# A change to a kernel

A Trainium2 kernel in raw Bass. Each change is traced through the code before it is run; then its result is given, and at the end why.

## The inputs

From the reference program:

~~~python
kernel_name = 'mk_adaln_d1_jaxref_r8_2598e1'
~~~

The reference program's inputs, by name, type and shape:

~~~text
L0_attn_x: float32 [16, 256, 256]
L0_attn_w0: float32 [2, 128, 128]
L0_attn_w1: float32 [2, 128, 128]
L0_attn_w2: float32 [2, 128, 128]
L0_attn_W_qkv: float32 [256, 768]
L0_attn_W_lr: float32 [256, 6]
L0_attn_b_lr: float32 [6]
L0_attn_W_proj: float32 [256, 256]
L0_attn_onorm_w: float32 [128]
L0_ffn_gate_w: float32 [64, 256]
L0_ffn_w_gate: float32 [64, 176, 256]
L0_ffn_w_up: float32 [64, 176, 256]
L0_ffn_w_down: float32 [64, 256, 176]
L0_ffn_sh_gate: float32 [352, 256]
L0_ffn_sh_up: float32 [352, 256]
L0_ffn_sh_down: float32 [256, 352]
L0_c: float32 [16, 256]
L0_wmod: float32 [256, 1536]
~~~

## The kernel

This version passes the check below. Parts that the changes do not touch are left out, as marked.

~~~python
from contextlib import ExitStack
import numpy as np
import concourse.bass as bass
from concourse import mybir
F32 = mybir.dt.float32
BF16 = mybir.dt.bfloat16
I32 = mybir.dt.int32
ACT = mybir.ActivationFunctionType
ALU = mybir.AluOpType
AX_X = mybir.AxisListType.X
P = 128
B, L, D = 16, 256, 256
H, HD = 2, 128
KD = D // P
N = B * L
UPB = L // P
NLR = 3 * H
CH = 64
NC = L // CH
BG = 4
NG = B // BG
E, TOPK = 64, 6
F, FS = 176, 352
# ... lines 24 to 29 stand in the diff
BIG = float(1 << 17)
class PhaseSems:
    def __init__(self, nc):
        self.nc, self.taken = nc, []
    def __enter__(self):
        return self
    def take(self, name):
        self.taken.append(self.nc.alloc_semaphore(name))
        return self.taken[-1]
    def __exit__(self, *failed):
        if not failed[0]:
            self.nc.clear_and_free_semaphores(self.taken)
            self.nc.all_engine_barrier()
class Sig:
    def __init__(self, sems, name, per, step=1, ahead=False):
        self.sem = sems.take(name)
        self.per, self.step, self.off = per, step, per if ahead else 0
    def prefill(self, eng):
        eng.sem_inc(self.sem, self.off * self.step)
    def at(self, it, j):
        return (it * self.per + (self.off + j)) * self.step
    def before(self, it, j):
        return (it * self.per + (self.off - self.per + j)) * self.step
def make_identity(nc, pool, ident, done, value=1.0):
    pool.memset(ident, 0.0).then_inc(done, 1)
    pool.wait_ge(done, 1)
    pool.affine_select(out=ident, in_=ident, compare_op=ALU.not_equal, fill=value, base=0,
                       pattern=[[-1, P]], channel_multiplier=1).then_inc(done, 1)
def phase_modulation(nc, T):
    with ExitStack() as ctx:
        sems = ctx.enter_context(PhaseSems(nc))
        def sb(name, shape, dt=F32):
            return ctx.enter_context(nc.sbuf_tensor("m_" + name, shape, dt))
        def sem(name):
            return sems.take(name)
# ... lines 65 to 97 left out
            def step(ins):
                ins.then_inc(dve_done, 1)
                n[0] += 1
                v.wait_ge(dve_done, n[0])
# ... lines 102 to 117 left out
def phase_qkv(nc, T):
    with ExitStack() as ctx:
        sems = ctx.enter_context(PhaseSems(nc))
        def sb(name, shape, dt=F32):
            return ctx.enter_context(nc.sbuf_tensor("q_" + name, shape, dt))
        def ps(name, shape, dt=F32):
            return ctx.enter_context(nc.psum_tensor("q_" + name, shape, dt))
        def sig(name, per, step=1, ahead=False):
            return Sig(sems, "q_" + name, per, step, ahead)
        ident = sb("ident", [P, P])
# ... lines 128 to 138 left out
        hT = sb("hT", [P, UPB, KD, P])
        ex = sb("ex", [P, UPB, 3 * D])
# ... lines 141 to 149 left out
        psH = ps("psH", [P, UPB, KD, P])
        psQ = ps("psQ", [P, UPB, 1024])
        psT = ps("psT", [P, 1024])
        wload = sems.take("q_wload")
        id_done = sems.take("q_ident")
        consts = sems.take("q_consts")
        carrier = sems.take("q_carrier")
# ... lines 157 to 162 left out
        h1 = sig("h1", 1)
        hd = sig("h", 1)
# ... lines 165 to 179 left out
        freed = sig("freed", 1, ahead=True)
# ... lines 181 to 183 left out
        def _(sp):
            def load(b):
                sp.dma_start(x[:, :, :], xv[bass.ds(b, 1), :, :, :].rearrange("b p u d -> (b p) u d")).then_inc(x_in.sem, 16)
                for j, dst in ((1, scale1), (0, shift)):
                    src = T["mod"][bass.ds(b, 1), j, :].broadcast_to([P, D])
                    sp.dma_start(dst[:, :], src).then_inc(x_in.sem, 16)
# ... lines 190 to 194 left out
            with sp.Fori(0, B) as it:
                sp.wait_ge(xnd.sem, xnd.at(it, 2))
                sp.sem_inc(carrier, 1)
                sp.wait_ge(hd.sem, hd.at(it, 1))
                sp.sem_inc(carrier, 1)
                load((it + 1) % B)
                for u in range(UPB):
                    row = it * L + u * P
                    sp.wait_ge(qkd.sem, qkd.at(it, u + 1))
                    sp.dma_start(T["kv"][bass.ds(row, P), :], y[:, u, D:3 * D]).then_inc(out.sem, 16)
                    sp.wait_ge(zd.sem, zd.at(it, u + 1))
                    sp.dma_start(T["zlr"][bass.ds(row, P), :], zl[:, u, :]).then_inc(out.sem, 16)
                    sp.wait_ge(tTd.sem, tTd.at(it, u + 1))
                    sp.sem_inc(carrier, 1)
# ... lines 209 to 211 left out
                sp.sem_inc(freed.sem, 1)
            sp.wait_ge(x_in.sem, x_in.at(B, 3))
        @block.gpsimd
        def _(pool):
# ... lines 216 to 220 left out
            with pool.Fori(0, B) as it:
                pool.wait_ge(ag.sem, ag.at(it, 2))
                pool.tensor_tensor(rstd[:, :], aggr[:, :, 1], eps[:, 0:UPB], ALU.add).then_inc(lv.sem, 1)
# ... lines 224 to 326 left out
def phase_rates(nc, T):
    with ExitStack() as ctx:
        sems = ctx.enter_context(PhaseSems(nc))
# ... lines 330 to 354 left out
def phase_fast_weights(nc, T):
# ... lines 356 to 358 left out
    with ExitStack() as ctx:
        sems = ctx.enter_context(PhaseSems(nc))
        def sb(name, shape, dt=F32):
            return ctx.enter_context(nc.sbuf_tensor("f_" + name, shape, dt))
        def sig(name, per, step=1, ahead=False):
            return Sig(sems, "f_" + name, per, step, ahead)
# ... lines 365 to 379 left out
        sg = sb("sg", [P, 2, D])
# ... lines 381 to 385 left out
        X = sb("X", [P, LOTS, Q, P], BF16)
# ... lines 387 to 414 left out
        firstsq, cleared = (sems.take("f_" + n) for n in ("firstsq", "cleared"))
        carrier = sems.take("f_carrier")
# ... lines 417 to 421 left out
        sgd = sig("sg", 1)
# ... lines 423 to 429 left out
        xd = sig("x", LOTS)
# ... lines 431 to 473 left out
        ofree = sig("ofree", 1, ahead=True)
# ... lines 475 to 520 left out
        def _(pe):
# ... lines 522 to 543 left out
            with pe.Fori(0, NG) as g:
                with pe.Fori(0, NC) as c:
# ... lines 546 to 589 left out
                    def poly(stage, m, a, ready, before, mine, done):
                        pe.wait_ge(ready.sem, ready.at(it, m + 1))
                        free_bank(it, m, before, mine)
                        dst = bank(stage, m)
# ... lines 594 to 765 left out
        def _(pool):
# ... lines 767 to 769 left out
            for n, (dst, value) in enumerate(((identb, 1.0), (identf, 1.0), (bc_hi, hi), (bc_lo, lo))):
                pool.memset(dst[:, :], 0.0).then_inc(cleared, 1)
                pool.wait_ge(cleared, n + 1)
                pool.affine_select(out=dst[:, :], in_=dst[:, :], compare_op=ALU.not_equal, fill=value, base=0,
                                   pattern=[[-1, P]], channel_multiplier=1).then_inc(consts, 1)
# ... lines 775 to 801 left out
def phase_project(nc, T):
    with ExitStack() as ctx:
        sems = ctx.enter_context(PhaseSems(nc))
        def sb(name, shape, dt=F32):
            return ctx.enter_context(nc.sbuf_tensor("p_" + name, shape, dt))
        def ps(name, shape, dt=F32):
            return ctx.enter_context(nc.psum_tensor("p_" + name, shape, dt))
        def sig(name, per, step=1, ahead=False):
            return Sig(sems, "p_" + name, per, step, ahead)
        KS = 3
        TAIL = FS - 2 * P
        ident = sb("ident", [P, P])
# ... lines 814 to 840 left out
        sgm = sb("sgm", [P, UPB, FS])
# ... lines 842 to 849 left out
        psD = ps("psD", [P, 512])
        wload, id_done, consts, scaled, carrier = (sems.take("p_" + n) for n in (
# ... lines 852 to 869 left out
        hd = sig("h", 1)
        htp = sig("htp", 1)
        htd = sig("ht", 1, ahead=True)
        gup = sig("gup", 2, ahead=True)
        lgd = sig("lg", 2)
        sgd = sig("sg", 2)
# ... lines 876 to 879 left out
        dp = sig("dp", 2)
        shd = sig("sh", 2, ahead=True)
        out = sig("out", 4, 16)
        freed = sig("freed", 1, ahead=True)
# ... lines 884 to 887 left out
        def _(sp):
            def load(b):
# ... lines 890 to 892 left out
                for j, dst in ((2, ga), (4, scale1), (3, shift)):
                    sp.dma_start(dst[:, :], T["mod"][bass.ds(b, 1), j, :].broadcast_to([P, D])).then_inc(in1.sem, 16)
            load(0)
            for dst, src in ((wproj, T["wproj"]), (wgate, T["gateT"]), (wsh[:, :, 0:FS], T["sgT"]), (wsh[:, :, FS:], T["suT"])):
                dst = dst if dst.shape[-1] == FS else dst[:, :, :]
                sp.dma_start(dst, src.rearrange("(k p) n -> p k n", p=P)).then_inc(wload, 16)
            sp.dma_start(wdn[:, 0:2, :], T["sdT"][0:2 * P, :].rearrange("(k p) n -> p k n", p=P)).then_inc(wload, 16)
            sp.dma_start(wdn[0:TAIL, 2, :], T["sdT"][2 * P:FS, :]).then_inc(wload, 16)
            sp.dma_start(onorm[:, :], T["onorm"].rearrange("(p a) -> p a", a=1)).then_inc(wload, 16)
            freed.prefill(sp)
            with sp.Fori(0, B) as it:
                sp.wait_ge(hd.sem, hd.at(it, 1))
                sp.sem_inc(carrier, 1)
# ... lines 906 to 909 left out
                sp.sem_inc(carrier, 1)
                sp.dma_start(rows("logits", it), lg[:, :, :]).then_inc(out.sem, 16)
                sp.wait_ge(shd.sem, shd.at(it, 2))
                sp.sem_inc(carrier, 1)
                sp.dma_start(rows("sh", it), sh[:, :, :]).then_inc(out.sem, 16)
                sp.wait_ge(out.sem, out.at(it, 4))
                sp.sem_inc(freed.sem, 1)
            sp.wait_ge(in1.sem, in1.at(B, 5))
        @block.gpsimd
        def _(pool):
# ... lines 920 to 924 left out
            with pool.Fori(0, B) as it:
                pool.wait_ge(ossd.sem, ossd.at(it, 1))
                pool.tensor_tensor(ors[:, :], oss[:, :], epsr[:, :], ALU.add).then_inc(or1.sem, 1)
# ... lines 928 to 930 left out
                pool.wait_ge(freed.sem, freed.before(it, 1))
                pool.tensor_tensor(x1[:, :, :], pg[:, :, :], x[:, :, :], ALU.add).then_inc(x1d.sem, 1)
                pool.wait_ge(ag.sem, ag.at(it, 2))
                pool.tensor_tensor(rstd[:, :], aggr[:, :, 1], eps[:, 0:UPB], ALU.add).then_inc(rs1.sem, 1)
# ... lines 935 to 940 left out
                pool.tensor_tensor(h2[:, :, :], xn[:, :, :], shift[:, :].unsqueeze(1).broadcast_to([P, UPB, D]),
                                   ALU.add).then_inc(hd.sem, 1)
        @block.tensor
        def _(pe):
# ... lines 945 to 947 left out
            pe.wait_ge(id_done, 2)
            pe.wait_ge(wload, 112)
            pe.wait_ge(scaled, 2)
            with pe.Fori(0, B) as it:
                pe.wait_ge(ond.sem, ond.at(it, 1))
                pe.wait_ge(htd.sem, htd.before(it, 1))
# ... lines 954 to 962 left out
                pe.wait_ge(hd.sem, hd.at(it, 1))
# ... lines 964 to 967 left out
                pe.wait_ge(htd.sem, htd.at(it, 1))
                for u in range(UPB):
# ... lines 970 to 976 left out
                    mm.then_inc(gup.sem, 1)
                for u in range(UPB):
# ... lines 979 to 989 left out
                    mm.then_inc(dp.sem, 1)
        @block.scalar
        def _(act):
# ... lines 993 to 996 left out
            with act.Fori(0, B) as it:
                act.wait_ge(otp.sem, otp.at(it, 1))
                act.activation(onT[:, :, :, :].rearrange("p u k t -> p (u k t)"),
                               psA[:, :, :, :].rearrange("p u k t -> p (u k t)"), ACT.Copy).then_inc(otd.sem, 1)
                act.wait_ge(htp.sem, htp.at(it, 1))
                act.wait_ge(gup.sem, gup.before(it, 2))
                act.activation(h2T[:, :, :, :].rearrange("p u k t -> p (u k t)"),
                               psA[:, :, :, :].rearrange("p u k t -> p (u k t)"), ACT.Copy).then_inc(htd.sem, 1)
                for u in range(UPB):
                    act.wait_ge(gup.sem, gup.at(it, u + 1))
                    act.activation(sgm[:, u, :], psG[:, 0:FS], ACT.Sigmoid).then_inc(sgd.sem, 1)
                for u in range(UPB):
                    act.wait_ge(hstp.sem, hstp.at(it, u + 1))
                    act.activation(hsT[:, u, 0:2, :].rearrange("p k t -> p (k t)"), psT[:, 0:2 * P], ACT.Copy)
                    act.activation(hsT[0:TAIL, u, 2, :], psT[0:TAIL, 2 * P:3 * P], ACT.Copy).then_inc(hstd.sem, 1)
                    act.wait_ge(dp.sem, dp.at(it, u + 1))
                    if u == 0:
                        act.wait_ge(freed.sem, freed.before(it, 1))
                    act.activation(sh[:, u, :], psD[:, 0:D], ACT.Copy).then_inc(shd.sem, 1)
        @block.vector
        def _(v):
# ... lines 1018 to 1022 left out
            with v.Fori(0, B) as it:
# ... lines 1024 to 1026 left out
                v.tensor_reduce(oss[:, :], osq[:, :, :].rearrange("p u (h d) -> p (u h) d", d=HD), AX_X, ALU.add).then_inc(ossd.sem, 1)
# ... lines 1028 to 1038 left out
                for u in range(UPB):
                    v.wait_ge(st.sem, st.at(it, u + 1))
                    v.sem_inc(carrier, 1)
                    v.bn_aggr(aggr[:, u, :], stats[:, u, :]).then_inc(ag.sem, 1)
                v.wait_ge(rs.sem, rs.at(it, 1))
                for u in range(UPB):
                    v.tensor_scalar(xn[:, u, :], x1[:, u, :], aggr[:, u, 0:1], rstd[:, u:u + 1],
                                    ALU.subtract, ALU.mult).then_inc(xnd.sem, 1)
                for u in range(UPB):
                    v.wait_ge(gup.sem, gup.at(it, u + 1))
                    if u == 0:
                        v.wait_ge(freed.sem, freed.before(it, 1))
                    v.tensor_copy(lg[:, u, :], psU[:, FS:FS + E]).then_inc(lgd.sem, 1)
                    v.wait_ge(sgd.sem, sgd.at(it, u + 1))
                    v.tensor_tensor(sgm[:, u, :], psG[:, 0:FS], sgm[:, u, :], ALU.mult).then_inc(h1d.sem, 1)
# ... lines 1054 to 1060 stand in the diff
        def sb(name, shape, dt=F32):
            return ctx.enter_context(nc.sbuf_tensor("t_" + name, shape, dt))
        lg = sb("lg", [P, TT, E])
        mx = sb("mx", [P, TT])
        p = sb("p", [P, TT, EP])
        rep = sb("rep", [P, TT, EP])
        top = sb("top", [P, TT, 8])
        tot = sb("tot", [P, TT])
        den = sb("den", [P, TT])
        M = sb("M", [P, TT, E])
        Mb = sb("Mb", [P, TT, E], BF16)
        Mc = sb("Mc", [P, TT, E], BF16)
        low = sb("low", [P, P], BF16)
        ones = sb("ones", [P, P], BF16)
        pos = sb("pos", [P, TT, E])
        ebase = sb("ebase", [P, E])
        wgt = sb("wgt", [P, TT, E])
        over = sb("over", [P, TT, E])
        key = sb("key", [P, TT, E])
        keys = sb("keys", [P, TT, 8])
# ... lines 1081 to 1094 stand in the diff
        def _(sp):
            sp.dma_start(lg[:, :, :], T["logits"].rearrange("(t p) e -> p t e", p=P)).then_inc(s_in, 16)
# ... lines 1097 to 1103 stand in the diff
            n = [0]
            def step(ins, name=None):
                ins.then_inc(s_v, 1)
                n[0] += 1
                if name:
                    marks[name] = n[0]
            def settle():
                v.wait_ge(s_v, n[0])
            v.memset(p[:, :, E:EP], -1.0)
            v.memset(Mc[:, 0, :], 0.0)
            step(v.memset(ones[:, :], 1.0))
            v.wait_ge(s_in, 16)
            step(v.tensor_reduce(mx[:, :], lg[:, :, :], AX_X, ALU.max))
            settle()
            step(v.tensor_tensor(lg[:, :, :], lg[:, :, :], mx[:, :].unsqueeze(2).broadcast_to([P, TT, E]), ALU.subtract), "sub")
            v.wait_ge(s_exp, 1)
            step(v.tensor_reduce(tot[:, :], p[:, :, 0:E], AX_X, ALU.add))
# ... lines 1121 to 1123 left out
            step(v.memset(top[:, :, TOPK:8], -1.0))
            step(v.tensor_reduce(den[:, :], top[:, :, 0:TOPK], AX_X, ALU.add))
            settle()
            for t in range(TT):
                step(v.match_replace(rep[:, t, :], top[:, t, :], p[:, t, :], -2.0))
            step(v.scalar_tensor_tensor(out=den[:, :], in0=tot[:, :], scalar=1e-20, in1=den[:, :], op0=ALU.mult, op1=ALU.add))
            settle()
            step(v.reciprocal(den[:, :], den[:, :]))
            step(v.tensor_scalar(M[:, :, :], rep[:, :, 0:E], -1.5, None, ALU.is_lt))
            settle()
            step(v.tensor_copy(Mb[:, :, :], M[:, :, :]))
            step(v.tensor_tensor(wgt[:, :, :], p[:, :, 0:E], M[:, :, :], ALU.mult))
            settle()
            step(v.tensor_tensor(wgt[:, :, :], wgt[:, :, :], den[:, :].unsqueeze(2).broadcast_to([P, TT, E]), ALU.mult))
            for t in range(1, TT):
                step(v.tensor_tensor(Mc[:, t, :], Mc[:, t - 1, :], Mb[:, t - 1, :], ALU.add))
                settle()
# ... lines 1141 to 1149 stand in the diff
            step(v.tensor_tensor(key[:, :, :], key[:, :, :], over[:, :, :], ALU.add))
            step(v.tensor_tensor(wgt[:, :, :], wgt[:, :, :], hit[:, :, :], ALU.mult))
            settle()
            step(v.tensor_tensor(key[:, :, :], key[:, :, :], M[:, :, :], ALU.mult))
            settle()
            for t in range(TT):
                step(v.max(keys[:, t, :], key[:, t, :]))
            settle()
            step(v.tensor_scalar(dest[:, :, :], keys[:, :, :], -1.0, None, ALU.add), "dest")
            for k in range(TOPK):
                step(v.tensor_tensor(hit[:, :, :], key[:, :, :], keys[:, :, k:k + 1].broadcast_to([P, TT, E]), ALU.is_equal))
                settle()
                step(v.tensor_tensor(hit[:, :, :], hit[:, :, :], wgt[:, :, :], ALU.mult))
                settle()
                step(v.tensor_reduce(wk[:, k, :], hit[:, :, :], AX_X, ALU.add))
# ... lines 1165 to 1170 stand in the diff
            act.preload_act_table_set("exp_and_others")
            act.wait_ge(s_v, marks["sub"])
            act.activation(p[:, :, 0:E], lg[:, :, :], ACT.Exp).then_inc(s_exp, 1)
        @block.tensor
        def _(pe):
            pe.wait_ge(s_low, 3)
            pe.wait_ge(s_v, marks["masks"])
            for c in range(4):
# ... lines 1179 to 1194 stand in the diff
            pool.memset(low[:, :], 1.0).then_inc(s_low, 1)
            pool.wait_ge(s_low, 2)
            pool.affine_select(out=low[:, :], in_=low[:, :], compare_op=ALU.is_gt, fill=0.0, base=0,
                               pattern=[[1, P]], channel_multiplier=-1).then_inc(s_low, 1)
            make_identity(nc, pool, ident[:, :], s_id)
            pool.wait_ge(s_pad, 16)
            pool.wait_ge(s_v, marks["dest"])
            for t in range(TT):
# ... lines 1203 to 1278 stand in the diff
            pool.memset(zero[:, :], 0).then_inc(cleared, 1)
# ... lines 1280 to 1382 stand in the diff
        def sb(name, shape, dt=F32):
            return ctx.enter_context(nc.sbuf_tensor("c_" + name, shape, dt))
        def sig(name, per, step=1, ahead=False):
            return Sig(sems, "c_" + name, per, step, ahead)
        idx = sb("idx", [P, UPB, 8], I32)
        zero = sb("zero", [P, 8], I32)
        g = [sb(f"g{i}", [P, TOPK, D]) for i in range(UPB)]
        x1 = sb("x1", [P, UPB, D])
        sh = sb("sh", [P, UPB, D])
        gb = sb("gb", [P, D])
        acc = sb("acc", [P, UPB, D])
        y = sb("y", [P, UPB, D])
        cleared, carrier = (sems.take("c_" + n) for n in ("cleared", "carrier"))
        l_in = sig("in", 3, 16)
        idxd = sig("idx", UPB)
        gi = [sig(f"gi{u}", TOPK, 16) for u in range(UPB)]
        accd = [sig(f"acc{u}", TOPK, ahead=True) for u in range(UPB)]
# ... lines 1400 to 1402 left out
        ofree = sig("ofree", 1, ahead=True)
# ... lines 1404 to 1407 left out
        def _(sp):
            ofree.prefill(sp)
            with sp.Fori(0, B) as it:
                sp.wait_ge(yd.sem, yd.before(it, 1))
                sp.sem_inc(carrier, 1)
                sp.dma_start(x1[:, :, :], rows("x1", it)).then_inc(l_in.sem, 16)
                sp.dma_start(sh[:, :, :], rows("sh", it)).then_inc(l_in.sem, 16)
                sp.dma_start(gb[:, :], T["mod"][bass.ds(it, 1), 5, :].broadcast_to([P, D])).then_inc(l_in.sem, 16)
                sp.wait_ge(yd.sem, yd.at(it, 1))
                sp.sem_inc(carrier, 1)
# ... lines 1418 to 1420 left out
                sp.sem_inc(ofree.sem, 1)
        @block.gpsimd
        def _(pool):
            pool.memset(zero[:, :], 0).then_inc(cleared, 1)
            for u in range(UPB):
                pool.memset(g[u][:, :, :], 0.0).then_inc(cleared, 1)
            pool.wait_ge(cleared, UPB + 1)
            with pool.Fori(0, B) as it:
                for u in range(UPB):
                    pool.wait_ge(accd[u].sem, accd[u].before(it, TOPK))
                    pool.tensor_tensor(idx[:, u, :], dest[:, bass.ds(it * UPB + u, 1), :].rearrange("p a b -> p (a b)"),
                                       zero[:, :], ALU.add).then_inc(idxd.sem, 1)
                    pool.wait_ge(idxd.sem, idxd.at(it, u + 1))
                    pool.sem_inc(carrier, 1)
# ... lines 1435 to 1441 stand in the diff
                accd[u].prefill(v)
            yd.prefill(v)
            with v.Fori(0, B) as it:
                v.wait_ge(l_in.sem, l_in.at(it, 3))
                v.wait_ge(yd.sem, yd.before(it, 1))
                for u in range(UPB):
                    v.wait_ge(gi[u].sem, gi[u].at(it, TOPK))
                for k in range(TOPK):
                    for u in range(UPB):
                        w = wk[:, k, bass.ds(it * UPB + u, 1)]
                        if k:
                            v.wait_ge(accd[u].sem, accd[u].at(it, k))
                        v.scalar_tensor_tensor(out=acc[:, u, :], in0=g[u][:, k, :], scalar=w,
                                               in1=(acc if k else sh)[:, u, :], op0=ALU.mult, op1=ALU.add).then_inc(accd[u].sem, 1)
                for u in range(UPB):
                    v.wait_ge(accd[u].sem, accd[u].at(it, TOPK))
                v.tensor_tensor(acc[:, :, :], acc[:, :, :], gb[:, :].unsqueeze(1).broadcast_to([P, UPB, D]), ALU.mult).then_inc(m1.sem, 1)
                v.wait_ge(m1.sem, m1.at(it, 1))
                v.wait_ge(ofree.sem, ofree.before(it, 1))
                v.tensor_tensor(y[:, :, :], acc[:, :, :], x1[:, :, :], ALU.add).then_inc(yd.sem, 1)
SCRATCH_KIND = "Internal"
# ... lines 1463 to 1469 stand in the diff
    phase_rates(nc, T)
    phase_fast_weights(nc, T)
    phase_project(nc, T)
# ... lines 1473 to 1481 stand in the diff
        ("wqkv", "L0_attn_W_qkv", None), ("wlr", "L0_attn_W_lr", None), ("blr", "L0_attn_b_lr", None),
        ("wproj", "L0_attn_W_proj", None), ("onorm", "L0_attn_onorm_w", None),
        ("gateT", "L0_ffn_gate_w", (1, 0)), ("wgT", "L0_ffn_w_gate", (0, 2, 1)), ("wuT", "L0_ffn_w_up", (0, 2, 1)),
        ("wdT", "L0_ffn_w_down", (0, 2, 1)), ("sgT", "L0_ffn_sh_gate", (1, 0)), ("suT", "L0_ffn_sh_up", (1, 0)),
        ("sdT", "L0_ffn_sh_down", (1, 0)), ("cT", "L0_c", (1, 0)), ("wmod", "L0_wmod", None)]
def kernel(**inputs):
    import numpy as _np
    import concourse.bacc as _bacc
    from concourse import mybir as _mybir
    from concourse.bass_utils import run_bass_kernel_spmd as _run
    nc = _bacc.Bacc("TRN2", target_bir_lowering=False, num_devices=1)
    arrays, tensors = {}, {}
    for key, name, perm in _INS:
        a = _np.asarray(inputs[name])
        a = _np.ascontiguousarray(a if perm is None else _np.transpose(a, perm))
        arrays[f"in_{key}"] = a
        tensors[key] = nc.dram_tensor(f"in_{key}", a.shape, _mybir.dt.from_np(a.dtype), kind="ExternalInput").ap()
    for key, shape in scratch_shapes().items():
        tensors[key] = nc.dram_tensor(f"scratch_{key}", shape, F32, kind=SCRATCH_KIND).ap()
    tensors["out"] = nc.dram_tensor("out_0_dram", (B, L, D), F32, kind="ExternalOutput").ap()
# ... lines 1502 to 1504 left out
~~~

## The check

Each version is built for the chip and then run in the instruction-level simulator with its race detector on. The run must end, and the outputs must be finite and agree with the reference within bounds. A version can fail by a data race, a semaphore race, a deadlock, NaN or inf, wrong values, a read of memory that it has not written, or a refusal by the build. The simulator fills memory that was never written with NaN and refuses most reads of bytes that still belong to an earlier tile.

## Change 1, to the kernel above

~~~diff
--- before.py
+++ after.py
@@ -24,6 +24,9 @@
 CAP = 2 * ((N * TOPK + E - 1) // E)
 CT = CAP // P
 TT = N // P
+NT = -(-((N * TOPK + E * (P - 1)) // P) // P) * P
+WRING = 8
+TILES_AHEAD = 8
 ACT_SET = "sigmoid_and_others"
 BASE_LR_INV = float(np.log(np.expm1(0.01)))
 NS_A, NS_B, NS_C = 3.4375, -4.78125, 2.03125
@@ -1054,7 +1057,7 @@
                     v.wait_ge(h1d.sem, h1d.at(it, u + 1))
                     v.wait_ge(hstp.sem, hstp.before(it, u + 1))
                     v.tensor_tensor(hs[:, u, :], psU[:, 0:FS], sgm[:, u, :], ALU.mult).then_inc(hsd.sem, 1)
-def phase_route(nc, T, dest, wk, slots):
+def phase_route(nc, T, dest, wk, slots, need, freed):
     EP = E + 2
     with ExitStack() as ctx:
         sems = ctx.enter_context(PhaseSems(nc))
@@ -1081,14 +1084,22 @@
         hit = sb("hit", [P, TT, E])
         wkf = sb("wkf", [P, TOPK, TT])
         tokid = sb("tokid", [P, TT])
-        pad = sb("pad", [P, E * CT])
-        tab = sb("tab", [P, 3, P])
+        cnt = sb("cnt", [P, E])
+        ntile = sb("ntile", [P, E])
+        end = sb("end", [P, 2, E])
+        tcol = sb("tcol", [P, NT // P])
+        ended = sb("ended", [P, NT // P, E])
+        texp = sb("texp", [P, NT // P])
+        pad = sb("pad", [P, NT])
+        tab = sb("tab", [P, NT // P, P])
         ident = sb("ident", [P, P])
         psC = ctx.enter_context(nc.psum_tensor("t_psC", [P, 4, 512], F32))
-        psI = ctx.enter_context(nc.psum_tensor("t_psI", [P, 3 * P], F32))
+        psI = ctx.enter_context(nc.psum_tensor("t_psI", [P, NT], F32))
+        psE = ctx.enter_context(nc.psum_tensor("t_psE", [P, 512], F32))
         s_in, s_v, s_exp, s_cnt, s_pool, s_id, s_pad, s_scat, s_tab, s_tp, s_low = (
             sems.take("t_" + n) for n in (
                 "in", "v", "exp", "cnt", "pool", "id", "pad", "scat", "tab", "tp", "low"))
+        s_need = sems.take("t_need")
         block = ctx.enter_context(nc.Block())
         marks = {}
         @block.sync
@@ -1097,7 +1108,7 @@
             sp.wait_ge(s_pool, 1)
             sp.dma_start(T["table"].rearrange("(p n) a -> p (n a)", p=P), pad[:, :]).then_inc(s_pad, 16)
             sp.wait_ge(s_scat, 16 * TT * TOPK)
-            sp.dma_start(tab[:, :, :], T["table"].rearrange("(c p n) a -> p c (n a)", c=3, p=P)).then_inc(s_tab, 16)
+            sp.dma_start(tab[:, :, :], T["table"].rearrange("(c p n) a -> p c (n a)", c=NT // P, p=P)).then_inc(s_tab, 16)
             sp.wait_ge(s_tab, 16)
         @block.vector
         def _(v):
@@ -1141,9 +1152,34 @@
             marks["masks"] = n[0]
             v.wait_ge(s_cnt, 1)
             step(v.tensor_copy(pos[:, :, :].rearrange("p t e -> p (t e)"), psC[:, :, :].rearrange("p c n -> p (c n)")))
+            step(v.tensor_copy(cnt[:, :], psE[:, 0:E]))
             settle()
+            step(v.tensor_scalar(ntile[:, :], cnt[:, :], 0.0, None, ALU.is_gt))
+            for c in range(1, CT):
+                settle()
+                step(v.scalar_tensor_tensor(out=ntile[:, :], in0=cnt[:, :], scalar=float(c * P), in1=ntile[:, :],
+                                            op0=ALU.is_gt, op1=ALU.add))
+            settle()
+            step(v.tensor_copy(end[:, 0, :], ntile[:, :]))
+            settle()
+            a, reach = 0, 1
+            while reach < E:
+                step(v.tensor_copy(end[:, 1 - a, 0:reach], end[:, a, 0:reach]))
+                step(v.tensor_tensor(end[:, 1 - a, reach:], end[:, a, reach:], end[:, a, 0:E - reach], ALU.add))
+                settle()
+                a, reach = 1 - a, 2 * reach
+            step(v.tensor_tensor(ebase[:, :], end[:, a, :], ntile[:, :], ALU.subtract))
+            step(v.memset(freed[:, 0:WRING], TILES_AHEAD))
+            step(v.tensor_scalar(freed[:, WRING:E], end[0:1, a, 0:E - WRING], float(TILES_AHEAD), None, ALU.add))
+            v.wait_ge(s_pool, 2)
+            for c in range(NT // P):
+                step(v.tensor_scalar(ended[:, c, :], end[:, a, :], tcol[:, c:c + 1], None, ALU.is_le))
+            settle()
+            step(v.tensor_scalar(ebase[:, :], ebase[:, :], float(P), 1.0, ALU.mult, ALU.add))
+            step(v.tensor_reduce(texp[:, :], ended[:, :, :], AX_X, ALU.add))
+            settle()
+            step(v.tensor_scalar(texp[:, :], texp[:, :], float(E - 1), 1.0, ALU.min, ALU.add), "texp")
             step(v.tensor_scalar(over[:, :, :], pos[:, :, :], float(CAP), BIG, ALU.is_ge, ALU.mult))
-            v.wait_ge(s_pool, 2)
             step(v.tensor_tensor(key[:, :, :], pos[:, :, :], ebase[:, :].unsqueeze(1).broadcast_to([P, TT, E]), ALU.add))
             step(v.tensor_scalar(hit[:, :, :], pos[:, :, :], float(CAP), None, ALU.is_lt))
             settle()
@@ -1165,6 +1201,8 @@
                 settle()
             v.wait_ge(s_tp, 1)
             step(v.tensor_copy(slots[:, :], psI[:, :]))
+            v.wait_ge(s_need, 1)
+            step(v.tensor_copy(need[:, :], psE[0:1, P:P + NT]))
             settle()
         @block.scalar
         def _(act):
@@ -1179,16 +1217,21 @@
                 tiles = slice(8 * c, 8 * c + 8)
                 pe.matmul(psC[:, c, :], low[:, :], Mb[:, tiles, :].rearrange("p t e -> p (t e)"), start=True, stop=False)
                 mm = pe.matmul(psC[:, c, :], ones[:, :], Mc[:, tiles, :].rearrange("p t e -> p (t e)"), start=False, stop=True)
-            mm.then_inc(s_cnt, 1)
+            pe.matmul(psE[:, 0:E], ones[:, :], Mb[:, TT - 1, :], start=True, stop=False)
+            pe.matmul(psE[:, 0:E], ones[:, :], Mc[:, TT - 1, :], start=False, stop=True).then_inc(s_cnt, 1)
+            pe.wait_ge(s_id, 2)
+            pe.wait_ge(s_v, marks["texp"])
+            for c in range(NT // P):
+                mm = pe.matmul(psE[0:1, (c + 1) * P:(c + 2) * P], texp[:, c:c + 1], ident[:, :], start=True, stop=True)
+            mm.then_inc(s_need, 1)
             pe.wait_ge(s_tab, 16)
-            pe.wait_ge(s_id, 2)
-            for c in range(3):
+            for c in range(NT // P):
                 mm = pe.transpose(psI[:, c * P:(c + 1) * P], tab[:, c, :], ident[:, :])
             mm.then_inc(s_tp, 1)
         @block.gpsimd
         def _(pool):
             pool.memset(pad[:, :], float(2 * N)).then_inc(s_pool, 1)
-            pool.iota(ebase[:, :], pattern=[[CAP, E]], base=1, channel_multiplier=0,
+            pool.iota(tcol[:, :], pattern=[[P, NT // P]], base=0, channel_multiplier=1,
                       allow_small_or_imprecise_dtypes=True).then_inc(s_pool, 1)
             pool.iota(tokid[:, :], pattern=[[P, TT]], base=0, channel_multiplier=1,
                       allow_small_or_imprecise_dtypes=True).then_inc(s_low, 1)
@@ -1203,76 +1246,72 @@
                 for k in range(TOPK):
                     pool.indirect_dma_start(out=T["table"], out_offset=bass.IndirectOffsetOnAxis(dest[:, t, k:k + 1], 0),
                                             in_=tokid[:, t:t + 1], in_offset=None,
-                                            bounds_check=E * CAP - 1, oob_is_err=False).then_inc(s_scat, 16)
-def phase_experts(nc, T, slots):
-    NE = 2
-    TI = NE * CT
+                                            bounds_check=NT * P - 1, oob_is_err=False).then_inc(s_scat, 16)
+def phase_experts(nc, T, slots, need, freed):
+    NB = WRING
+    TI = 8
     TAIL = F - P
-    GB = 4
+    GB = 8
+    OB = 4
+    NI = NT // TI
     with ExitStack() as ctx:
         sems = ctx.enter_context(PhaseSems(nc))
         def sb(name, shape, dt=F32):
             return ctx.enter_context(nc.sbuf_tensor("e_" + name, shape, dt))
         def ps(name, shape, dt=F32):
             return ctx.enter_context(nc.psum_tensor("e_" + name, shape, dt))
-        def sig(name, per, step=1, ahead=False):
-            return Sig(sems, "e_" + name, per, step, ahead)
         ident = sb("ident", [P, P])
-        wgu = sb("wgu", [P, NE, KD, 2 * F])
-        wd = sb("wd", [P, NE, 2, D])
+        wgu = sb("wgu", [P, NB, KD, 2 * F])
+        wd = sb("wd", [P, NB, 2, D])
         xg = [sb(f"xg{i}", [P, D]) for i in range(GB)]
         idx = sb("idx", [P, TI], I32)
-        zero = sb("zero", [P, CT], I32)
+        zero = sb("zero", [P, TI // 2], I32)
         xT = sb("xT", [P, 2, KD, P])
         sgm = sb("sgm", [P, 2, F])
         hh = sb("hh", [P, 2, F])
         hT = sb("hT", [P, 2, 2, P])
-        eo = sb("eo", [P, 4, D])
+        eo = sb("eo", [P, OB, D])
         psX = ps("psX", [P, 2, 512])
         psGU = ps("psGU", [P, 2, 512])
         psH = ps("psH", [P, 2, 512])
         psD = ps("psD", [P, 2, 512])
-        id_done, cleared, carrier = (sems.take("e_" + n) for n in ("ident", "cleared", "carrier"))
-        w_in = [sig(f"w_in{i}", 4, 16) for i in range(NE)]
-        gi = [sig(f"gi{i}", TI // GB, 16) for i in range(GB)]
-        idxd = sig("idx", NE)
-        xp = sig("xp", TI, ahead=True)
-        xd = sig("x", TI, ahead=True)
-        gup = sig("gup", TI, ahead=True)
-        sgd = sig("sg", TI)
-        h1 = sig("h1", TI)
-        hd = sig("h", TI, ahead=True)
-        hp = sig("hp", TI, ahead=True)
-        htd = sig("ht", TI, ahead=True)
-        dp = sig("dp", TI, ahead=True)
-        eod = sig("eo", TI, ahead=True)
-        out = [sig(f"out{i}", TI // 4, 16) for i in range(4)]
-        ofree = sig("ofree", TI, ahead=True)
+        id_done, cleared, carrier, a_carrier, w_in, ready = (sems.take("e_" + n) for n in (
+            "ident", "cleared", "carrier", "a_carrier", "w_in", "ready"))
+        gi = [sems.take(f"e_gi{i}") for i in range(GB)]
+        out = [sems.take(f"e_out{i}") for i in range(OB)]
+        idxd = sems.take("e_idx")
+        xp, xd, gup, sgd, h1, hd, hp, htd, dp, eod = (sems.take("e_" + n) for n in (
+            "xp", "x", "gup", "sg", "h1", "h", "hp", "ht", "dp", "eo"))
         block = ctx.enter_context(nc.Block())
         eov = T["eo"].rearrange("(r p) n -> r p n", p=P)
+        def thru(n):
+            return TILES_AHEAD + 1 + n
+        def steps(eng, step, before, after):
+            for n in range(-before, TI):
+                step(n, n % TI)
+            with eng.Fori(1, NI) as it:
+                for j in range(TI):
+                    step(it * TI + j, j)
+            for n in range(NT, NT + after):
+                step(n, n % TI)
+        def real(n, lag):
+            return not isinstance(n, int) or 0 <= n - lag < NT
         @block.sync
         def _(sp):
-            ofree.prefill(sp)
-            with sp.Fori(0, E // NE) as it:
-                for e in range(NE):
-                    sp.wait_ge(dp.sem, dp.before(it, (e + 1) * CT))
-                    sp.sem_inc(carrier, 1)
-                    ex = it * NE + e
-                    for c, key in enumerate(("wgT", "wuT")):
-                        sp.dma_start(wgu[:, e, :, c * F:(c + 1) * F], T[key].rearrange("e (k p) n -> e p k n", p=P)
-                                     [bass.ds(ex, 1), :, :, :].rearrange("e p k n -> (e p) k n")).then_inc(w_in[e].sem, 16)
-                    sp.dma_start(wd[:, e, 0, :], T["wdT"][bass.ds(ex, 1), 0:P, :].rearrange("e p n -> (e p) n")).then_inc(w_in[e].sem, 16)
-                    sp.dma_start(wd[0:TAIL, e, 1, :], T["wdT"][bass.ds(ex, 1), P:F, :].rearrange("e p n -> (e p) n")).then_inc(w_in[e].sem, 16)
-                for j in range(TI):
-                    sp.wait_ge(eod.sem, eod.at(it, j + 1))
-                    sp.sem_inc(carrier, 1)
-                    sp.dma_start(eov[bass.ds(it * TI + j, 1), :, :].rearrange("r p n -> (r p) n"), eo[:, j % 4, :]).then_inc(out[j % 4].sem, 16)
-                    if j >= 2:
-                        sp.wait_ge(out[(j - 2) % 4].sem, out[(j - 2) % 4].at(it, (j - 2) // 4 + 1))
-                        sp.sem_inc(ofree.sem, 1)
-                for j in (TI - 2, TI - 1):
-                    sp.wait_ge(out[j % 4].sem, out[j % 4].at(it, j // 4 + 1))
-                    sp.sem_inc(ofree.sem, 1)
+            with sp.Fori(0, E) as ex:
+                sp.wait_ge(dp, sp.value_load(freed[0:1, bass.ds(ex, 1)], min_val=1, max_val=TILES_AHEAD + NT))
+                sp.sem_inc(carrier, 1)
+                buf = ex % NB
+                for c, key in enumerate(("wgT", "wuT")):
+                    sp.dma_start(wgu[:, bass.ds(buf, 1), :, c * F:(c + 1) * F].rearrange("p b k n -> p (b k) n"),
+                                 T[key].rearrange("e (k p) n -> e p k n", p=P)
+                                 [bass.ds(ex, 1), :, :, :].rearrange("e p k n -> (e p) k n")).then_inc(w_in, 16)
+                sp.dma_start(wd[:, bass.ds(buf, 1), 0, :].rearrange("p b n -> p (b n)"),
+                             T["wdT"][bass.ds(ex, 1), 0:P, :].rearrange("e p n -> (e p) n")).then_inc(w_in, 16)
+                sp.dma_start(wd[0:TAIL, bass.ds(buf, 1), 1, :].rearrange("p b n -> p (b n)"),
+                             T["wdT"][bass.ds(ex, 1), P:F, :].rearrange("e p n -> (e p) n")).then_inc(w_in, 16)
+                sp.wait_ge(w_in, (ex + 1) * 64)
+                sp.sem_inc(ready, 1)
         @block.gpsimd
         def _(pool):
             make_identity(nc, pool, ident[:, :], id_done)
@@ -1280,103 +1319,119 @@
             for i in range(GB):
                 pool.memset(xg[i][:, :], 0.0).then_inc(cleared, 1)
             pool.wait_ge(cleared, GB + 1)
-            with pool.Fori(0, E // NE) as it:
+            with pool.Fori(0, NI) as it:
                 for j in range(TI):
-                    if j % CT == 0:
-                        pool.wait_ge(xp.sem, xp.before(it, j + CT))
-                        pool.tensor_tensor(idx[:, j:j + CT], slots[:, bass.ds(it * TI + j, CT)], zero[:, :], ALU.add).then_inc(idxd.sem, 1)
-                        pool.wait_ge(idxd.sem, idxd.at(it, j // CT + 1))
-                    pool.wait_ge(xp.sem, xp.before(it, j + 1 + TI - GB) if j < GB else xp.at(it, j + 1 - GB))
+                    n = it * TI + j
+                    if j % 4 == 0:
+                        pool.wait_ge(xp, thru(n - 5))
+                        pool.tensor_tensor(idx[:, j:j + 4], slots[:, bass.ds(n, 4)], zero[:, :], ALU.add).then_inc(idxd, 1)
+                        pool.wait_ge(idxd, it * 2 + (j // 4 + 1))
+                    pool.wait_ge(xp, thru(n - GB))
                     pool.sem_inc(carrier, 1)
                     pool.indirect_dma_start(out=xg[j % GB][:, :], out_offset=None, in_=T["h2"],
                                             in_offset=bass.IndirectOffsetOnAxis(idx[:, j:j + 1], 0),
-                                            bounds_check=N - 1, oob_is_err=False).then_inc(gi[j % GB].sem, 16)
+                                            bounds_check=N - 1, oob_is_err=False).then_inc(gi[j % GB], 16)
         @block.tensor
         def _(pe):
             for s in (xp, gup, hp, dp):
-                s.prefill(pe)
+                pe.sem_inc(s, TILES_AHEAD)
             pe.wait_ge(id_done, 2)
-            with pe.Fori(0, E // NE) as it:
-                def prev(sg, j, lag):
-                    pe.wait_ge(sg.sem, sg.before(it, j + 1 + TI - lag) if j < lag else sg.at(it, j + 1 - lag))
-                def turn_x(j):
-                    pe.wait_ge(gi[j % GB].sem, gi[j % GB].at(it, j // GB + 1))
-                    prev(xd, j, 2)
-                    for k in range(KD):
-                        mm = pe.transpose(psX[:, j % 2, k * P:(k + 1) * P], xg[j % GB][:, k * P:(k + 1) * P], ident[:, :])
-                    mm.then_inc(xp.sem, 1)
-                def gate_up(j):
-                    e = j // CT
-                    if j % CT == 0:
-                        pe.wait_ge(w_in[e].sem, w_in[e].at(it, 4))
-                    pe.wait_ge(xd.sem, xd.at(it, j + 1))
-                    prev(hd, j, 2)
-                    for k in range(KD):
-                        mm = pe.matmul(psGU[:, j % 2, 0:2 * F], xT[:, j % 2, k, :], wgu[:, e, k, :], start=(k == 0), stop=(k == KD - 1))
-                    mm.then_inc(gup.sem, 1)
-                def turn_h(j):
-                    pe.wait_ge(hd.sem, hd.at(it, j + 1))
-                    prev(htd, j, 2)
-                    pe.transpose(psH[:, j % 2, 0:P], hh[:, j % 2, 0:P], ident[:, :])
-                    pe.transpose(psH[0:TAIL, j % 2, P:2 * P], hh[:, j % 2, P:F], ident[:, :]).then_inc(hp.sem, 1)
-                def down(j):
-                    e = j // CT
-                    pe.wait_ge(htd.sem, htd.at(it, j + 1))
-                    prev(eod, j, 2)
-                    pe.matmul(psD[:, j % 2, 0:D], hT[:, j % 2, 0, :], wd[:, e, 0, :], start=True, stop=False)
-                    pe.matmul(psD[:, j % 2, 0:D], hT[0:TAIL, j % 2, 1, :], wd[0:TAIL, e, 1, :], start=False, stop=True).then_inc(dp.sem, 1)
-                turn_x(0)
-                for j in range(TI + 2):
-                    if j + 1 < TI:
-                        turn_x(j + 1)
-                    if 1 <= j < TI + 1:
-                        turn_h(j - 1)
-                    if j < TI:
-                        gate_up(j)
-                    if j >= 1 and j - 1 < TI:
-                        down(j - 1)
+            bufs = {}
+            def turn_x(n, j):
+                pe.wait_ge(gi[j % GB], (n - j) // TI * 16 + 16 if isinstance(n, int) else (n - j + TI) * (16 // TI))
+                pe.wait_ge(xd, thru(n - 2))
+                for k in range(KD):
+                    mm = pe.transpose(psX[:, j % 2, k * P:(k + 1) * P], xg[j % GB][:, k * P:(k + 1) * P], ident[:, :])
+                mm.then_inc(xp, 1)
+            def expert_of(n):
+                return pe.value_load(need[0:1, n:n + 1] if isinstance(n, int) else need[0:1, bass.ds(n, 1)],
+                                     min_val=1, max_val=E)
+            def gate_up(n, j):
+                e1 = expert_of(n)
+                pe.wait_ge(ready, e1)
+                pe.wait_ge(xd, thru(n))
+                pe.wait_ge(hd, thru(n - 2))
+                for k in range(KD):
+                    mm = pe.matmul(psGU[:, j % 2, 0:2 * F], xT[:, j % 2, k, :],
+                                   wgu[:, bass.ds((e1 + (NB - 1)) % NB, 1), k, :].rearrange("p b n -> p (b n)"),
+                                   start=(k == 0), stop=(k == KD - 1))
+                mm.then_inc(gup, 1)
+            def turn_h(n, j):
+                pe.wait_ge(hd, thru(n))
+                pe.wait_ge(htd, thru(n - 2))
+                pe.transpose(psH[:, j % 2, 0:P], hh[:, j % 2, 0:P], ident[:, :])
+                pe.transpose(psH[0:TAIL, j % 2, P:2 * P], hh[:, j % 2, P:F], ident[:, :]).then_inc(hp, 1)
+            def down(n, j):
+                e1 = expert_of(n)
+                pe.wait_ge(htd, thru(n))
+                pe.wait_ge(eod, thru(n - 2))
+                buf = bass.ds((e1 + (NB - 1)) % NB, 1)
+                pe.matmul(psD[:, j % 2, 0:D], hT[:, j % 2, 0, :], wd[:, buf, 0, :].rearrange("p b n -> p (b n)"),
+                          start=True, stop=False)
+                pe.matmul(psD[:, j % 2, 0:D], hT[0:TAIL, j % 2, 1, :], wd[0:TAIL, buf, 1, :].rearrange("p b n -> p (b n)"),
+                          start=False, stop=True).then_inc(dp, 1)
+            def step(n, j):
+                if real(n, -1):
+                    turn_x(n + 1, (j + 1) % TI)
+                if real(n, 0):
+                    gate_up(n, j)
+                if real(n, 1):
+                    turn_h(n - 1, (j - 1) % TI)
+                if real(n, 2):
+                    down(n - 2, (j - 2) % TI)
+            steps(pe, step, 1, 2)
         @block.scalar
         def _(act):
-            xd.prefill(act)
-            eod.prefill(act)
+            for s in (xd, eod):
+                act.sem_inc(s, TILES_AHEAD)
+            for s in out:
+                act.sem_inc(s, 16)
             act.preload_act_table_set(ACT_SET)
-            with act.Fori(0, E // NE) as it:
-                def prev(sg, j, lag):
-                    act.wait_ge(sg.sem, sg.before(it, j + 1 + TI - lag) if j < lag else sg.at(it, j + 1 - lag))
-                for j in range(TI + 2):
-                    if j < TI:
-                        act.wait_ge(xp.sem, xp.at(it, j + 1))
-                        prev(gup, j, 2)
-                        act.activation(xT[:, j % 2, :, :].rearrange("p k t -> p (k t)"), psX[:, j % 2, 0:KD * P], ACT.Copy).then_inc(xd.sem, 1)
-                    if 1 <= j < TI + 1:
-                        act.wait_ge(gup.sem, gup.at(it, j))
-                        act.activation(sgm[:, (j - 1) % 2, :], psGU[:, (j - 1) % 2, 0:F], ACT.Sigmoid).then_inc(sgd.sem, 1)
-                    if j >= 2:
-                        i = j - 2
-                        act.wait_ge(dp.sem, dp.at(it, i + 1))
-                        prev(ofree, i, 4)
-                        act.activation(eo[:, i % 4, :], psD[:, i % 2, 0:D], ACT.Copy).then_inc(eod.sem, 1)
+            def round_of(n, j):
+                return n // OB * 16 if isinstance(n, int) else (n - j % OB) * (16 // OB)
+            def step(n, j):
+                if real(n, -1):
+                    m = n + 1
+                    act.wait_ge(xp, thru(m))
+                    act.wait_ge(gup, thru(m - 2))
+                    act.activation(xT[:, (j + 1) % 2, :, :].rearrange("p k t -> p (k t)"), psX[:, (j + 1) % 2, 0:KD * P],
+                                   ACT.Copy).then_inc(xd, 1)
+                if real(n, 0):
+                    act.wait_ge(gup, thru(n))
+                    act.activation(sgm[:, j % 2, :], psGU[:, j % 2, 0:F], ACT.Sigmoid).then_inc(sgd, 1)
+                if real(n, 2):
+                    m, b = n - 2, (j - 2) % TI
+                    act.wait_ge(dp, thru(m))
+                    act.wait_ge(out[b % OB], round_of(m, b) + 16)
+                    act.activation(eo[:, b % OB, :], psD[:, b % 2, 0:D], ACT.Copy).then_inc(eod, 1)
+                if real(n, 3):
+                    m, b = n - 3, (j - 3) % TI
+                    act.wait_ge(eod, thru(m))
+                    act.sem_inc(a_carrier, 1)
+                    dst = eov[m, :, :] if isinstance(m, int) else eov[bass.ds(m, 1), :, :].rearrange("r p n -> (r p) n")
+                    act.dma_start(dst, eo[:, b % OB, :]).then_inc(out[b % OB], 16)
+            steps(act, step, 1, 3)
+            for b in range(OB):
+                act.wait_ge(out[b], 16 * (NT // OB + 1))
         @block.vector
         def _(v):
-            hd.prefill(v)
-            htd.prefill(v)
-            with v.Fori(0, E // NE) as it:
-                def prev(sg, j, lag):
-                    v.wait_ge(sg.sem, sg.before(it, j + 1 + TI - lag) if j < lag else sg.at(it, j + 1 - lag))
-                for j in range(TI + 1):
-                    if j < TI:
-                        b = j % 2
-                        v.wait_ge(sgd.sem, sgd.at(it, j + 1))
-                        v.tensor_tensor(sgm[:, b, :], psGU[:, b, 0:F], sgm[:, b, :], ALU.mult).then_inc(h1.sem, 1)
-                        v.wait_ge(h1.sem, h1.at(it, j + 1))
-                        prev(hp, j, 2)
-                        v.tensor_tensor(hh[:, b, :], psGU[:, b, F:2 * F], sgm[:, b, :], ALU.mult).then_inc(hd.sem, 1)
-                    if j >= 1:
-                        i, b = j - 1, (j - 1) % 2
-                        v.wait_ge(hp.sem, hp.at(it, i + 1))
-                        prev(dp, i, 2)
-                        v.tensor_copy(hT[:, b, 0, :], psH[:, b, 0:P])
-                        v.tensor_copy(hT[0:TAIL, b, 1, :], psH[0:TAIL, b, P:2 * P]).then_inc(htd.sem, 1)
+            for s in (sgd, h1, hd, htd):
+                v.sem_inc(s, TILES_AHEAD)
+            def step(n, j):
+                if real(n, 1):
+                    m, b = n - 1, (j - 1) % 2
+                    v.wait_ge(hp, thru(m))
+                    v.wait_ge(dp, thru(m - 2))
+                    v.tensor_copy(hT[:, b, 0, :], psH[:, b, 0:P])
+                    v.tensor_copy(hT[0:TAIL, b, 1, :], psH[0:TAIL, b, P:2 * P]).then_inc(htd, 1)
+                if real(n, 0):
+                    b = j % 2
+                    v.wait_ge(sgd, thru(n))
+                    v.tensor_tensor(sgm[:, b, :], psGU[:, b, 0:F], sgm[:, b, :], ALU.mult).then_inc(h1, 1)
+                    v.wait_ge(h1, thru(n))
+                    v.wait_ge(hp, thru(n - 2))
+                    v.tensor_tensor(hh[:, b, :], psGU[:, b, F:2 * F], sgm[:, b, :], ALU.mult).then_inc(hd, 1)
+            steps(v, step, 0, 1)
 def phase_combine(nc, T, dest, wk):
     with ExitStack() as ctx:
         sems = ctx.enter_context(PhaseSems(nc))
@@ -1435,7 +1490,7 @@
                     for k in range(TOPK):
                         pool.indirect_dma_start(out=g[u][:, k, :], out_offset=None, in_=T["eo"],
                                                 in_offset=bass.IndirectOffsetOnAxis(idx[:, u, k:k + 1], 0),
-                                                bounds_check=E * CAP - 1, oob_is_err=False).then_inc(gi[u].sem, 16)
+                                                bounds_check=NT * P - 1, oob_is_err=False).then_inc(gi[u].sem, 16)
         @block.vector
         def _(v):
             for u in range(UPB):
@@ -1463,7 +1518,7 @@
 def scratch_shapes():
     return {"mod": (B, 6, D), "kv": (N, 2 * D), "lr": (N, NLR), "zlr": (N, NLR), "qkvT": (3 * H, HD, N),
             "o": (N, D), "x1": (N, D), "h2": (N, D), "sh": (N, D), "logits": (N, E),
-            "table": (E * CAP, 1), "eo": (E * CAP, D)}
+            "table": (NT * P, 1), "eo": (NT * P, D)}
 def program(nc, T):
     phase_modulation(nc, T)
     phase_qkv(nc, T)
@@ -1473,9 +1528,11 @@
     with ExitStack() as ctx:
         dest = ctx.enter_context(nc.sbuf_tensor("dest", [P, TT, 8], I32))
         wk = ctx.enter_context(nc.sbuf_tensor("wk", [P, TOPK, TT], F32))
-        slots = ctx.enter_context(nc.sbuf_tensor("slots", [P, E * CT], I32))
-        phase_route(nc, T, dest, wk, slots)
-        phase_experts(nc, T, slots)
+        slots = ctx.enter_context(nc.sbuf_tensor("slots", [P, NT], I32))
+        need = ctx.enter_context(nc.sbuf_tensor("need", [1, NT], I32))
+        freed = ctx.enter_context(nc.sbuf_tensor("freed", [1, E], I32))
+        phase_route(nc, T, dest, wk, slots, need, freed)
+        phase_experts(nc, T, slots, need, freed)
         phase_combine(nc, T, dest, wk)
 _INS = [("x", "L0_attn_x", None), ("w0", "L0_attn_w0", None), ("w1", "L0_attn_w1", None), ("w2", "L0_attn_w2", None),
         ("w0T", "L0_attn_w0", (0, 2, 1)), ("w1T", "L0_attn_w1", (0, 2, 1)), ("w2T", "L0_attn_w2", (0, 2, 1)),
~~~

### Trace

1. The diff, hunk by hunk.
   - Constants: adds NT, WRING=8, TILES_AHEAD=8.
   - `phase_route` buffers: adds cnt, ntile, end, tcol, ended, texp and psE, resizes pad, tab and psI, adds semaphore s_need.
   - sync: the table reload uses c=NT//P.
   - vector: counts per expert, prefix sum, ebase, freed, texp; at the tail, need.
   - tensor: psE count matmuls, need matmuls, NT//P transposes.
   - gpsimd: iota now fills tcol; scatter bound is NT*P-1.
   - `phase_experts`: rewritten with a weight ring, bare semaphores, `thru`, `steps` and `real`.
   - combine: gather bound. Scratch shapes: table and eo. `program`: slots, need, freed.

2. Constants. N=4096, TOPK=6, E=64, P=128, so CAP=768, CT=6, TT=32. `(24576 + 64*127)//128` = 32704//128 = 255, and rounding up to a multiple of 128 gives NT=256. The sum of ceil(n_e/128) is at most 255, so every tile fits.

3. Counts. `ones` against Mb[:, 31] plus `ones` against Mc[:, 31] gives each expert's total on every partition. Mc values are at most 31, exact in bf16. `s_cnt` rides the last psE matmul, and the Trainium skill's TensorE page says matmuls complete in program order, so psC is covered as well. cnt is settled before ntile reads it. ntile adds `cnt > 0, 128, ..., 640`, at most 6.

4. Prefix sum. reach = 1, 2, 4, 8, 16, 32, with `settle()` in each trip and alternating halves of end; a returns to 0. end is inclusive, ebase = end - ntile is the first tile, later scaled by 128 plus 1. tcol[p, c] = p + 128c is awaited by `v.wait_ge(s_pool, 2)`, and ended is settled before the reduce. Does a tile past the total index expert 64? `min(63)` then `+1` gives 64, that is expert 63 plus one. Closed.

5. need. Matmul c has lhsT texp[:, c:c+1] of [128,1] and rhs ident of [128,128], output psE[0:1, 128(c+1):128(c+2)]. The copy reads columns 128 to 383, the same ones. PE waits for texp, and vector's cnt read was settled earlier, so psE's count read is over. Vector reads psI and psE after s_tp and s_need, when PE has finished both. No bank is shared in time.

6. Table. pad is [128,256], 32768 entries, matching (NT*P, 1). tab[p, c, n] = table[(c*128+p)*128+n], and its transpose puts tile c*128+p in column c*128+p of psI, as slots wants. Over-capacity keys carry BIG = 131072 and exceed the bound 32767. Pad rows hold 8192, above N-1, so those gathers skip and leave xg's zeroed or stale finite rows.

7. Weight ring. For ex >= 8, `freed` is 8 + end[ex-8], and dp starts at 8 and rises by one per tile, so the wait means that the last tile of expert ex-8 is finished. Can `ready` block PE in a cycle? When `gate_up(n)` blocks, down has run through n-3, so dp = 8+n-2. Loading expert e needs 8+end[e-8], which requires the seven experts between to hold at least 2 tiles together. At 384 tokens per expert on average this is a very mild condition. `w_in` is awaited at the full 64 per expert before `ready` rises, which fits the completion rule on the DMA page.

8. Gathers. Pool issues tile n on gi[j % 8] with TI=GB=8, so each gi gets exactly one gather per trip of `pool.Fori(0, NI)`, NI=32. No prefill touches gi, so each gi ends at 32*16 = 512. idx columns j..j+3 are rewritten after `thru(n - 5)`, when tiles n-8..n-5 have been gathered and transposed. Closed.

9. PE first trips. `steps(pe, step, 1, 2)` runs n=-1..7 as Python ints. At n=-1, `real(-1, -1)` tests 0 <= 0 < 256, so `turn_x(0, 0)` waits gi[0] >= 16. At n=7, `turn_x(8, 0)` waits gi[0] >= 8//8*16+16 = 32, the second gather. Right.

10. PE middle trip. it=1, j=0: n=8, `turn_x(9, 1)` waits (9-1+8)*2 = 32 on gi[1], the second gather. it=1, j=7: n=15, `turn_x(16, 0)` waits (16+8)*2 = 48 on gi[0], the third gather. Right.

11. PE last trip. it=31, j=7: n is a loop expression with value 255. Does a guard stop the look-ahead to tile 256? `real` returns `not isinstance(n, int) or ...`; inside the Fori n is no int, so it is True for every lag, including -1. The loop covers `it` from 1 to NI-1=31 with all eight j, so `turn_x(n + 1, 0)` is emitted and executed for tile 256. Its wait is (256-0+8)*2 = 528 on gi[0].

12. Can gi[0] reach 528? From step 8 its total is 512; the only increments are Pool's 32 gathers. `Fori(0, NI)` excludes its upper end, as `Fori(0, B)` with `it` indexing a B-row tensor shows elsewhere. So 528 is never met and PE stops before `gate_up(255)`, with down(253..255) also unissued.

13. Consequences on other engines. ACT's look-ahead at the same trip has m=256 and waits `xp >= thru(256)` = 265. xp ends at 8+256 = 264 after tile 255, so ACT stops there as well, before its sigmoid for tile 255. Vector then lacks sgd for tile 255. No engine can supply the missing increment, so the block cannot end.

14. Remaining places. In ACT's out ring, tile 4 waits 32 on out[0] (prefill 16 plus tile 0's store), and in the loop m=6, b=6 gives (6-2)*4+16 = 32, consistent. ACT waits for `eod` before its DMA reads eo. Vector waits dp(m-2) before rewriting hT and hp(n-2) before rewriting hh. PE rewrites psX after xd(n-2), psGU after hd(n-2), psH after htd(n-2) and psD after eod(n-2). No unordered pair is seen before the last trip.

15. Weighing. The possible ring stall of step 7 needs a very skewed routing. The tile-256 wait of steps 11 to 13 depends on no data and is met on every schedule: 528 wanted, 512 available. The forecast is a hang in `phase_experts`, at the last trip of the tensor loop. The remaining doubt is whether some operand form such as `value_load` or a computed ring index is refused earlier, which the printed lines do not suggest.

Verdict before the run: it deadlocks (chance of passing: 3 in 100).

### Result

The version deadlocked.

~~~text
DeadlockException: Deadlock detected!
simulate(): machine quiescent with 5 timeline(s) still parked — deadlock:
  The program has branches, so an instruction said to be still to come may never run.
  Core 0: PE is stuck at I-4158 (EventSemaphore, just before kernel.py:1344): e_gi0 (Sem106) is 512 and must be >= 528. Everything found on this core that adds to it has run; PL I-3061 (DMACopy, kernel.py:1331) is the last in program order.
  Core 0: DVE is stuck at I-4742 (EventSemaphore, just before kernel.py:1425): e_hp (Sem125) is 262 and must be >= 263. PE I-3663 (Matmult, kernel.py:1363) adds 1 on each pass of its loop, and PE is stuck in that loop at I-4158; 8 more instructions would add to it.
  Core 0: PL is stuck at I-4772 (EventSemaphore, just before kernel.py:44): barrier_Pool_Activation_PE_DVE_SP_gather (Sem96) is 1 and must be >= 4. ACT I-4763 (Drain) would add 1, but comes 23 instructions after I-4542, where ACT is stuck; 14 more instructions would add to it.
  Core 0: ACT is stuck at I-4542 (EventSemaphore, just before kernel.py:1397): e_xp (Sem119) is 264 and must be >= 265. PE I-3619 (Matmult, kernel.py:1344) adds 1 on each pass of its loop, and PE is stuck in that loop at I-4158; 7 more instructions would add to it.
  Core 0: SP is stuck at I-4770 (EventSemaphore): barrier_Pool_Activation_PE_DVE_SP_release (Sem97) is 0 and must be >= 1. PL I-4773 (EventSemaphore, just before kernel.py:44) would add 4, but comes 1 instruction after I-4772, where PL is stuck; 3 more instructions would add to it.
~~~

## Trying a fix

Steps 11 to 13 found it: e_gi0 at 512 against 528 is PE's wait for tile 256, and e_xp at 264 against 265 is ACT's. The repair must give `real` an int n in the last trip; changing `steps` mends both engines.

~~~diff
--- before.py
+++ after.py
@@ -1290,8 +1290,8 @@
             for n in range(-before, TI):
                 step(n, n % TI)
-            with eng.Fori(1, NI) as it:
+            with eng.Fori(1, NI - 1) as it:
                 for j in range(TI):
                     step(it * TI + j, j)
-            for n in range(NT, NT + after):
+            for n in range(NT - TI, NT + after):
                 step(n, n % TI)
         def real(n, lag):
~~~

The loop now ends at tile 247, and tiles 248 to 255 run with Python ints, so `real(255, -1)` is False. Their integer forms want 512 on each gi, which Pool supplies, and ACT's closing wait of 1040 equals 16 plus 64 stores of 16. The new risks are more unrolled `value_load` calls for register allocation, and a fault in `phase_combine` that the hang hid. Both look small. Chance of passing: 88 in 100.

The patched version passed the check.

The run confirms that the block ends once `step` gets the Python ints 248 to 255; the patched version was not run on a chip. The integer form wants 512 only on `gi[1]` to `gi[7]`: tile 248 is still turned inside the loop, at n = 247, where the loop form wants (248 + 8) * 2 = 512 on `gi[0]`. The patch cures the fault and keeps the look-ahead, giving up only looped code for one trip of eight tiles. "The repair must give `real` an int n" is too strong: dropping the look-ahead lag would also do. `real` still passes every loop expression, so its guard is the place to harden.

## Why change 1 failed

The rule is that a wait must be reachable by the increments the program can still make. It follows from the code and the message. A chip would hang too: the Trainium skill's page on debugging hangs lists unsatisfiable semaphore waits as a cause.

Before the change, the guard `if j + 1 < TI` tested a Python int inside each trip, so `turn_x(j + 1)` did not look past the trip that its tile belonged to.

The trace in hindsight. The forecast was right, and by the true cause. Steps 11 and 12 decided it and hold. Step 13 gave DVE's missing sgd for tile 255; the message shows DVE parked two waits earlier in the same trip, on hp for tile 254, which agrees with that step.

The runs settle two doubts: the build accepted `value_load` and the computed ring index, and the ring stall of step 7 did not occur on this routing. The patched version keeps that ring and completed on these inputs. Step 12 inferred the upper end of `Fori` from other loops; the count in the message confirms it.

To carry over. When a change software-pipelines a runtime loop with peeled Python ends, evaluate each stage guard with the loop expression as its argument, and compare the look-ahead stage's wait in the last trip with the producer's total increments.
